# Transformer layer: gated rotary attention and ternary feed-forward with low-rank update

A Trainium2 kernel in raw Bass, and a series of changes to it. Each change is traced through the code, then its result is given.

The kernel runs two batches of 2048 positions through grouped-query attention with rotary embeddings and an output gate, then through a squared-ReLU feed-forward block whose weights are reduced to ternary values plus a gated low-rank term. A setup phase builds those weights once, and each batch then runs a front of seven query and key projections, a loop over four query chunks with four head pairs of sixteen key steps each, and a closing feed-forward loop. The tensor engine computes projections, scores, the products behind the row maxima and sums into the PSUM tensors `sc`, `mx`, `ob` and `misc`; the scalar engine takes exponentials and copies banks out; the vector and pool engines do reductions, rotary arithmetic and gating; the sync engine issues the transfers. Every engine has its own instruction stream, and counting semaphores order the streams. The helper `done` adds the four increments with which most of those semaphores are primed.

## The inputs

The reference program's inputs, by name, type and shape:

~~~text
L0_attn_hidden_states: float32 [2, 2048, 256]
L0_attn_Wq: float32 [256, 1024]
L0_attn_Wk: float32 [256, 128]
L0_attn_Wv: float32 [256, 128]
L0_attn_Wo: float32 [512, 256]
L0_ffn_fast_b: float32 [16, 16]
L0_ffn_w_fc: float32 [1024, 256]
L0_ffn_w_proj: float32 [256, 1024]
L0_ffn_u: float32 [1024, 16]
L0_ffn_v: float32 [16, 256]
L0_ffn_gate: float32 []
~~~

## The kernel

This version passes the check below. Parts that the changes do not touch are left out, as marked.

~~~python
from contextlib import ExitStack
import numpy as np
import concourse.bass as bass
from concourse import mybir
F32 = mybir.dt.float32
F32R = mybir.dt.float32r
ALU = mybir.AluOpType
ACT = mybir.ActivationFunctionType
AX_X = mybir.AxisListType.X
P = 128
BATCH, SEQ, HID = 2, 2048, 256
HEADS, KVH, D = 8, 2, 64
ROT = D // 4
FFN, RANK = 1024, 16
EPS = 1e-5
CHUNK = 512
NCH = SEQ // CHUNK
PAIRS = HEADS // 2
UNITS = NCH * PAIRS
STEPS = SEQ // P
HC = HID // P
KEYCH = SEQ // CHUNK
TILES = CHUNK // P
MAXES = 2 * TILES * KEYCH
JT = FFN // P
STAGES = NCH + UNITS
RING = 4
SLOTS = 4
LEAD = 12
HEAD = 12
RECIP_STEPS = (4, 6, 8, 10)
PARTS = len(RECIP_STEPS)
AHEAD = 3
PRIME = 4
def done(n):
    return n + PRIME
def attention_steps(eng, emit):
    for k in range(HEAD):
        emit(0, k)
    with eng.Fori(0, NCH - 1) as c:
        for k in range(HEAD, HEAD + PAIRS * STEPS):
            emit(c, k)
    for k in range(HEAD, PAIRS * STEPS):
        emit(NCH - 1, k)
def first(c, p):
    return isinstance(c, int) and c == 0 and p == 0
def exists(c, p, ahead):
    return not (isinstance(c, int) and c == NCH - 1 and p + ahead >= PAIRS)
def layer_kernel(nc, x, xT, wq, wk, wv, wo, fast_bT, w_fc, w_proj, uT, v_lr, gate, tables, ident_in, out):
    ctx = ExitStack()
    with ctx:
        def sb(name, shape, dt=F32):
            return ctx.enter_context(nc.sbuf_tensor(name, shape, dt))
        def ps(name, shape):
            return ctx.enter_context(nc.psum_tensor(name, shape, F32))
        def sem(name):
            return ctx.enter_context(nc.semaphore(name))
# ... lines 58 to 111 left out
        wfc_w = og[:, 4:8, :].rearrange("p a (b c) -> p (a b) c", c=HID)
        wp_nat = og[:, 8:12, :].rearrange("p (a b) c -> p a (b c)", a=HC)
        wp_w = og[:, 12:16, :].rearrange("p (a b) c -> p a (b c)", a=HC)
        spare = oge[:, :, :].rearrange("p a n -> p (a n)")
        uT_sb = spare[0:RANK, 0:FFN]
        v_lr_sb = spare[0:RANK, FFN:FFN + HID]
        bv_sb = spare[0:RANK, FFN + HID:FFN + 2 * HID]
        fbT_sb = maxp[0:RANK, 0, 0:RANK]
        sc = ps("sc", [P, 4, CHUNK])
        mx = ps("mx", [P, 2, CHUNK])
        ob = ps("ob", [P, CHUNK])
        misc = ps("misc", [P, CHUNK])
        ffn_loaded = sem("ffn_loaded")
        weights_loaded = sem("weights_loaded")
        setup_pe = sem("setup_pe")
        setup_act = sem("setup_act")
        setup_dve = sem("setup_dve")
        ones_set = sem("ones_set")
        rot_cleared = sem("rot_cleared")
        xT_loaded = sem("xT_loaded")
        tables_loaded = [sem(f"tables_loaded{i}") for i in range(SLOTS)]
        rot_placed = [sem(f"rot_placed{i}") for i in range(SLOTS)]
        placed = [sem(f"placed{i}") for i in range(SLOTS)]
        m_placed = sem("m_placed")
        xres_loaded = sem("xres_loaded")
# ... lines 137 to 150 left out
        PE_SEMS = [q_ready, v_ready, max_ready, mt_ready, scores_ready, pv_done, den_ready, gate_ready,
# ... lines 152 to 163 left out
        ACT_SEMS = [q_copied, v_copied, *rounded, probs_ready, gate_copied, o_copied, attn_copied,
# ... lines 165 to 179 left out
        DVE_SEMS = [maxed, max8_done, m_copied, sum_b, den_used, recip_done, ln_chain, res_done, sq_split, y2_summed,
# ... lines 181 to 186 left out
        POOL_SEMS = [sum_a, og_step, squared, *rope_step, *low_done]
# ... lines 188 to 190 left out
        FRONT = [("q", 0, 0, "dve"), ("k", 0, 1, "pool"), ("k", 1, 2, "dve"), ("k", 2, 3, "pool"),
                 ("k", 3, 0, "pool"), ("q", 1, 1, "pool"), ("q", 2, 0, "pool")]
        PRO = len(FRONT)
        per_batch = [sum(f[2] == slot for f in FRONT) + (UNITS - AHEAD + slot) // 2 * (slot < 2) for slot in range(SLOTS)]
        def front(s):
            return FRONT[s][2], sum(f[2] == FRONT[s][2] for f in FRONT[:s])
        def behind(p, c):
            slot = (p + 1) % 2
            return slot, sum(f[2] == slot for f in FRONT) + c * (PAIRS // 2) + p // 2
        def uses(stage, b):
            return b * per_batch[stage[0]] + stage[1]
        def placed_before(stage, b, more=0):
            slot, local = stage
            local = local + more
            k_at = [f[0] for f in FRONT if f[2] == slot].index("k")
            k_counted = not isinstance(local, int) or local > k_at
            return 96 + 96 * local - 32 * k_counted + b * (96 * per_batch[slot] - 32)
        def rope(eng, stage, b):
            slot, i = stage[0], uses(stage, b)
            eng.wait_ge(rot_placed[slot], 32 * (i + 1))
            eng.wait_ge(tables_loaded[slot], 16 * (i + 1))
            eng.tensor_tensor(raw[slot], raw[slot], table[slot][:, 0, :], ALU.mult).then_inc(rope_step[slot], 1)
            eng.tensor_tensor(rot[slot], rot[slot], table[slot][:, 1, :], ALU.mult).then_inc(rope_step[slot], 1)
        def rope_add(eng, stage, b):
            slot, i = stage[0], uses(stage, b)
            eng.wait_ge(rope_step[slot], done(3 * i + 2))
            eng.tensor_tensor(raw[slot], raw[slot], rot[slot], ALU.add).then_inc(rope_step[slot], 1)
        def rope_low(eng, stage, b):
            slot, i = stage[0], uses(stage, b)
            eng.wait_ge(rounded[slot], done(i + 1))
            eng.wait_ge(placed[slot], placed_before(stage, b))
            eng.tensor_tensor(low[slot], raw[slot], high[slot].bitcast(F32), ALU.subtract).then_inc(low_done[slot], 1)
        def add_exponentials(eng, ops, b, c, k, hd, summed):
            p, t = k // STEPS, k % STEPS
            n = (b * UNITS + c * PAIRS) * STEPS + k
            cols = slice(hd * CHUNK, (hd + 1) * CHUNK)
            total, part = acc[:, p % 2, cols], probs[:, k % RING, cols]
            if t == 1:
                eng.wait_ge(probs_ready, done(n + 1))
                eng.wait_ge(den_ready, done(b * UNITS + c * PAIRS + p - 1))
                ops.tensor_tensor(total, probs[:, (k - 1) % RING, cols], part, ALU.add).then_inc(summed, 2)
            elif t > 1:
                eng.wait_ge(probs_ready, done(n + 1))
                eng.wait_ge(summed, done(n))
                ops.tensor_tensor(total, total, part, ALU.add).then_inc(summed, 1)
        FRONT_BANKS = [misc, ob]
        MAX_PAIRS = [mx[:, :, :], sc[:, 2:4, :]]
        ROTARY_ROWS = slice(0, P, 4)
        block = ctx.enter_context(nc.Block())
        @block.sync
        def _(sp):
            sp.sem_inc(m_placed, 16)
            sp.sem_inc(y_stored, 16)
            for slot in range(SLOTS):
                sp.sem_inc(placed[slot], 96)
            for dst, src in (
                    (ident[:, :], ident_in), (gate_sb[:, :], gate), (uT_sb, uT), (v_lr_sb, v_lr), (fbT_sb, fast_bT),
                    (wfc_nat, w_fc.rearrange("(j p) c -> p j c", p=P)),
                    (wp_nat, w_proj.rearrange("(h p) j -> p h j", p=P))):
                sp.dma_start(dst, src).then_inc(ffn_loaded, 16)
            sp.dma_start(xT_sb[:, :, :], xT_v[:, :, 0:SEQ]).then_inc(xT_loaded, 16)
            for dst, src in (
                    (wqg_sb[:, :, :], wq.rearrange("(h p) n -> p h n", p=P)),
                    (wk_sb[:, :, :], wk.rearrange("(h p) n -> p h n", p=P)),
                    (wv_sb[:, :, :], wv.rearrange("(h p) n -> p h n", p=P)),
                    (wo_sb[:, :, :], wo.rearrange("(h p) n -> p h n", p=P))):
                sp.dma_start(dst, src).then_inc(weights_loaded, 16)
            def load_tables(stage, b, chunk, rows=slice(None)):
                slot = stage[0]
                sp.wait_ge(low_done[slot], done(uses(stage, b)))
                sp.dma_start(table[slot][rows], tables[rows, bass.ds(chunk, 1), :, :].rearrange("p a b n -> p (a b) n"))\
                  .then_inc(tables_loaded[slot], 16)
            def swap_rows(stage, number, b):
                slot = stage[0]
                sp.wait_ge(q_copied, done(b * STAGES + number + 1))
                for to, frm in ((0, 4), (4, 0)):
                    sp.dma_start(rot[slot][to::8], raw[slot][frm::8]).then_inc(rot_placed[slot], 16)
            def place(stage, b, targets):
                slot = stage[0]
                sp.wait_ge(low_done[slot], done(uses(stage, b) + 1))
                for part, hd, dst in targets:
                    src = raw_words(part[slot][hd * D:(hd + 1) * D])
                    if len(dst.shape) == 3:
                        src = src.unsqueeze(1).broadcast_to([D, 2, CHUNK])
                    sp.dma_start(raw_words(dst), src).then_inc(placed[slot], 16)
            def k_targets(n):
                keys = slice(n * CHUNK, (n + 1) * CHUNK)
                return [t for g in range(KVH) for t in ((high, g, kab[0:D, :, g, keys]), (low, g, ka[D:P, g, keys]))]
            def q_targets(slot):
                return [t for hd in range(2) for t in (
                    (high, hd, qa[0:D, slot, hd, :]), (high, hd, qa[D:P, slot, hd, :]), (low, hd, qb[0:D, slot, hd, :]))]
            def place_max(b, c, p):
                sp.wait_ge(m_copied, done(b * UNITS + c * PAIRS + p + 1))
                sp.dma_start(raw_words(qb[D:D + 1, p % PAIRS, :, :]), raw_words(mrow[:, :])).then_inc(m_placed, 16)
            def step(b):
                def emit(c, k):
                    p, t = k // STEPS, k % STEPS
                    unit = b * UNITS + c * PAIRS + p
                    if t == 2 and has_q(c, p):
                        load_tables(behind(p, c), b, c + (p + AHEAD) // PAIRS, ROTARY_ROWS)
                    if t == 6 and has_q(c, p):
                        swap_rows(behind(p, c), PRO + c * PAIRS + p, b)
                    if t == 14 and has_q(c, p):
                        place(behind(p, c), b, q_targets((p + AHEAD) % PAIRS))
                    if t == 13 and exists(c, p, 1):
                        place_max(b, c, p + 1)
                return emit
            for slot in range(2):
                load_tables((slot, 0), 0, 0)
            with sp.Fori(0, BATCH) as b:
                sp.wait_ge(ones_set, 3)
                sp.wait_ge(y2_summed, done(b * NCH))
                def front_tables(s):
                    load_tables(front(s), b, FRONT[s][1] if FRONT[s][0] == "k" else 0,
                                ROTARY_ROWS if FRONT[s][2] < 2 else slice(None))
                def front_swap(s):
                    swap_rows(front(s), s, b)
                def front_place(s):
                    what, n = FRONT[s][0:2]
                    place(front(s), b, k_targets(n) if what == "k" else q_targets(n))
# ... lines 311 to 331 left out
                def load_residual(c):
                    n = b * NCH + c
                    if c == 0:
                        sp.wait_ge(og_step, done(2 * UNITS * (b + 1)))
                    sp.wait_ge(res_done, done(n * TILES))
                    sp.dma_start(xres, x_tiles[:, n, :, :]).then_inc(xres_loaded, 16)
                load_residual(0)
                with sp.If(b < BATCH - 1):
                    sp.wait_ge(gate_ready, done((b + 1) * UNITS))
                    sp.dma_start(xT_sb[:, :, :], xT_v[:, :, SEQ:2 * SEQ]).then_inc(xT_loaded, 16)
                    for slot in range(2):
                        sp.dma_start(table[slot][ROTARY_ROWS], tables[ROTARY_ROWS, 0, :, :])\
                          .then_inc(tables_loaded[slot], 16)
                load_residual(1)
                for c in range(NCH):
                    n = b * NCH + c
                    sp.wait_ge(post_done, done(n + 1))
                    sp.dma_start(out_tiles[:, n, :, :], yout).then_inc(y_stored, 16)
                    if c + 2 < NCH:
                        load_residual(c + 2)
            sp.wait_ge(y_stored, 16 * (BATCH * NCH + 1))
        @block.tensor
        def _(pe):
            for s in PE_SEMS:
                pe.sem_inc(s, PRIME)
            pe.wait_ge(ffn_loaded, 16 * 7)
            nc.tensor.matmul(misc[0:RANK, 0:HID], fbT_sb, v_lr_sb, start=True, stop=True).then_inc(setup_pe, 1)
            pe.wait_ge(setup_act, 1)
            for j in range(JT):
                mm = nc.tensor.matmul(sc[:, j // 2, (j % 2) * HID:(j % 2 + 1) * HID],
                                      uT_sb[:, j * P:(j + 1) * P], bv_sb, start=True, stop=True)
            mm.then_inc(setup_pe, 1)
            pe.wait_ge(setup_dve, 1)
            banks = [mx[:, 0, :], mx[:, 1, :], ob[:, :], misc[:, :]]
            for h in range(HC):
                for j in range(JT):
                    tr = nc.tensor.transpose(banks[2 * h + j // 4][:, (j % 4) * P:(j % 4 + 1) * P],
                                             wfc_w[:, j, h * P:(h + 1) * P], ident[:, :])
            tr.then_inc(setup_pe, 1)
            pe.wait_ge(setup_dve, 2)
            for j in range(JT):
                for h in range(HC):
                    tr = nc.tensor.transpose(sc[:, j // 2, (j % 2) * HID + h * P:(j % 2) * HID + (h + 1) * P],
                                             wp_w[:, h, j * P:(j + 1) * P], ident[:, :])
            pe.wait_ge(setup_act, 2)
            pe.wait_ge(ones_set, 3)
            for i in range(2):
                mm = nc.tensor.matmul(misc[i * D:(i + 1) * D, 0:HID], ones[:, :], wp_scale[:, :],
                                      start=True, stop=True)
            mm.then_inc(setup_pe, 1)
            pe.wait_ge(setup_act, 3)
            def project(w, col, chunk, semaphore, bank=misc):
                for h in range(HC):
                    mm = nc.tensor.matmul(bank[:, :], w[:, h, col:col + P],
                                          xT_sb[:, h, bass.ds(chunk * CHUNK, CHUNK)],
                                          start=(h == 0), stop=(h == HC - 1))
                mm.then_inc(semaphore, 1)
# ... lines 389 to 397 left out
            def row_max(b, c, p, j):
# ... lines 399 to 404 left out
                nc.tensor.matmul(mx[:, j % 2, :], qa[:, p % PAIRS, hd, st * P:(st + 1) * P],
                                 ka[:, p % PAIRS // 2, kc * CHUNK:(kc + 1) * CHUNK],
                                 start=True, stop=True).then_inc(max_ready, 1)
            def max_transpose(b, c, p):
                pe.wait_ge(max8_done, done(b * UNITS + c * PAIRS + p + 1))
                nc.tensor.transpose(misc[0:2 * TILES, 0:P], max8[:, :], ident[:, :]).then_inc(mt_ready, 1)
            def scores(b, c, k):
                p, t = k // STEPS, k % STEPS
# ... lines 413 to 436 left out
            def denominators(b, c, p):
                unit = b * UNITS + c * PAIRS + p
                pe.wait_ge(sum_a, done((unit + 1) * STEPS))
                pe.wait_ge(sum_b, done((unit + 1) * STEPS))
                for hd in range(2):
                    mm = nc.tensor.matmul(misc[hd * D:(hd + 1) * D, :], ones[:, :],
                                          acc[:, p % 2, hd * CHUNK:(hd + 1) * CHUNK], start=True, stop=True)
                mm.then_inc(den_ready, 1)
            def step(b):
                def emit(c, k):
                    p, t = k // STEPS, k % STEPS
                    unit = b * UNITS + c * PAIRS + p
                    def look_ahead(j):
                        ahead = 1 + j // MAXES
                        if exists(c, p, ahead):
                            row_max(b, c, p + ahead, j % MAXES)
                    if not (isinstance(c, int) and c == NCH - 1 and k == PAIRS * STEPS - 1):
                        scores(b, c, k + 1)
                    look_ahead(LEAD + 2 * t)
                    if t % 2 == 0:
                        look_ahead(LEAD + 2 * t + 1)
                    if t % 2:
                        weighted_v(b, c, k - 1)
                        weighted_v(b, c, k)
                    if t == 1 and not first(c, p):
                        pe.wait_ge(gate_copied, done(unit))
                        denominators(b, c, p - 1)
                    if t == 5 and has_q(c, p):
                        if first(c, p):
                            pe.wait_ge(m_copied, done(unit + 1))
                        else:
                            pe.wait_ge(den_used, done(unit))
                        project(wqg_sb, (p + AHEAD) % PAIRS * P, c + (p + AHEAD) // PAIRS, q_ready)
                    if t == 11 and exists(c, p, 1):
                        if has_q(c, p):
                            pe.wait_ge(q_copied, done(b * STAGES + c * PAIRS + PRO + p + 1))
                        else:
                            pe.wait_ge(den_used, done(unit))
                        max_transpose(b, c, p + 1)
                    if t == 13:
                        if exists(c, p, 1):
                            pe.wait_ge(m_copied, done(unit + 2))
                        else:
                            pe.wait_ge(den_used, done(unit))
                        project(wqg_sb, HEADS * D + p % PAIRS * P, c, gate_ready)
                    if t % 2:
                        look_ahead(LEAD + 2 * t + 1)
                return emit
            def output_projection(n, c):
                pe.wait_ge(attn_copied, done(n * HC))
                for h in range(HC):
                    for p in range(PAIRS):
                        mm = nc.tensor.matmul(sc[:, h, :], wo_sb[:, p, h * P:(h + 1) * P],
                                              og[:, c * PAIRS + p, :], start=(p == 0), stop=(p == PAIRS - 1))
                    mm.then_inc(attn_ready, 1)
# ... lines 492 to 500 left out
            def x1_transposes(n, x1):
                pe.wait_ge(x1_done, done((n + 1) * TILES))
                pe.wait_ge(relu_done, done(n * JT))
                for h in range(HC):
                    for i in range(TILES):
                        tr = nc.tensor.transpose(mx[:, h, i * P:(i + 1) * P], x1[:, i, h * P:(h + 1) * P], ident[:, :])
                    tr.then_inc(x1t_ready, 1)
# ... lines 508 to 529 left out
            with pe.Fori(0, BATCH) as b:
# ... lines 531 to 533 left out
                def front_project(s):
                    what, n = FRONT[s][0:2]
                    if s >= 2:
                        pe.wait_ge(q_copied, done(b * STAGES + s - 1))
                    if what == "k":
                        project(wk_sb, 0, n, q_ready, FRONT_BANKS[s % 2])
                    else:
                        project(wqg_sb, n * P, 0, q_ready, FRONT_BANKS[s % 2])
                def front_maxima(n):
                    s = [f[0:2] for f in FRONT].index(("k", n))
                    if n == 0:
                        pe.wait_ge(placed[0], placed_before(front(0), b, 1))
                    pe.wait_ge(placed[FRONT[s][2]], placed_before(front(s), b, 1))
                    for i in range(TILES * n, TILES * (n + 1)):
                        pe.wait_ge(maxed, done(b * UNITS * MAXES + 2 * max(i - 1, 0)))
                        for half in range(2):
                            hd, st = i % TILES // 2, i % 2 * 2 + half
# ... lines 551 to 564 left out
                for j in range(4):
                    row_max(b, 0, 1, j)
                pe.wait_ge(q_copied, done(b * STAGES + PRO))
                max_transpose(b, 0, 0)
                for j in range(4, LEAD):
# ... lines 570 to 585 left out
                        if c + 2 == NCH - 1:
                            pe.wait_ge(og_step, done(2 * UNITS * (b + 1)))
                        output_projection(first_n + c + 2, c + 2)
                    ffn_down(first_n + c, range(JT - 2))
                    if c + 1 < NCH:
                        x1_transposes(first_n + c + 1, x1s[(c + 1) % 2])
                    ffn_down(first_n + c, range(JT - 2, JT))
        @block.scalar
        def _(act):
            for s in ACT_SEMS:
                act.sem_inc(s, PRIME)
            act.wait_ge(setup_pe, 1)
            nc.scalar.copy(bv_sb, misc[0:RANK, 0:HID]).then_inc(setup_act, 1)
            act.wait_ge(setup_pe, 3)
            for h in range(HC):
                for q, bank in enumerate(([mx[:, 0, :], mx[:, 1, :]], [ob[:, :], misc[:, :]])[h]):
                    last = nc.scalar.copy(wfcT[:, h, q * CHUNK:(q + 1) * CHUNK], bank)
            last.then_inc(setup_act, 1)
            act.wait_ge(setup_pe, 4)
            for q in range(4):
                nc.scalar.copy(wpT[:, 2 * q:2 * q + 2, :], sc[:, q, :].rearrange("p (a c) -> p a c", a=2))
            last = nc.scalar.copy(wp_scale[:, :], misc[:, 0:HID])
            last.then_inc(setup_act, 1)
            def copy_stage(stage, number, b, in_front=False):
                slot = stage[0]
                if slot >= 2:
                    act.wait_ge(rot_cleared, b + 1)
                act.wait_ge(q_ready, done(b * STAGES + number + 1))
                act.wait_ge(low_done[slot], done(uses(stage, b)))
                bank = FRONT_BANKS[number % 2] if in_front else misc
                nc.scalar.copy(raw[slot], bank[:, :]).then_inc(q_copied, 1)
            def round_stage(stage, b):
                slot = stage[0]
                if slot >= 2:
                    act.wait_ge(y_stored, 16 * (NCH * b + 1))
                act.wait_ge(rope_step[slot], done(3 * uses(stage, b) + 3))
                act.wait_ge(placed[slot], placed_before(stage, b))
                nc.scalar.copy(high[slot], raw[slot]).then_inc(rounded[slot], 1)
            def copy_v(g, b):
                act.wait_ge(v_ready, done(b * TILES + g + 1))
                nc.scalar.copy(v_sb[:, g * TILES:(g + 1) * TILES, :],
                               sc[:, g % 2, :].rearrange("p (a c) -> p a c", a=TILES)).then_inc(v_copied, 1)
            def copy_o(b, c, p):
                unit = b * UNITS + c * PAIRS + p
                act.wait_ge(pv_done, done((unit + 1) * STEPS))
                act.wait_ge(og_step, done(2 * unit))
                nc.scalar.copy(o_sb, ob[:, :]).then_inc(o_copied, 1)
            def step(b):
                def emit(c, k):
                    p, t = k // STEPS, k % STEPS
                    unit = b * UNITS + c * PAIRS + p
                    n = (b * UNITS + c * PAIRS) * STEPS + k
                    act.wait_ge(scores_ready, done(n + 1))
                    act.wait_ge(pv_done, done(n + 1 - RING))
                    act.wait_ge(sum_a, done(n + 1 - RING))
                    act.wait_ge(sum_b, done(n + 1 - RING))
                    nc.scalar.activation(probs[:, k % RING, :].rearrange("p (h n) -> p h n", h=2),
                                         sc[:, 2 * (k % 2):2 * (k % 2) + 2, :], ACT.Exp,
                                         scale=float(D) ** -0.5).then_inc(probs_ready, 1)
                    if t == 0 and not first(c, p):
                        copy_o(b, c, p - 1)
                    if t == 6 and has_q(c, p):
                        copy_stage(behind(p, c), PRO + c * PAIRS + p, b)
                    if t == 14:
                        act.wait_ge(gate_ready, done(unit + 1))
                        act.wait_ge(og_step, done(2 * unit))
                        nc.scalar.activation(e_sb, misc[:, :], ACT.Exp, scale=-1.0)
                        nc.scalar.copy(g_sb, misc[:, :]).then_inc(gate_copied, 1)
                    if t == 11 and has_q(c, p):
                        round_stage(behind(p, c), b)
                return emit
            def copy_attention(n):
                act.wait_ge(tr_ready, done(2 * n))
                for h in range(HC):
                    act.wait_ge(attn_ready, done(n * HC + h + 1))
                    nc.scalar.copy(attnT[:, h, :], sc[:, h, :]).then_inc(attn_copied, 1)
            def deviation(count):
                act.wait_ge(var_ready, done(count + 1))
                nc.scalar.activation(std[:, :], var_eps[:, :], ACT.Sqrt).then_inc(std_done, 1)
            def copy_x1(n):
                act.wait_ge(ffn1_ready, done(n * JT))
                for h in range(HC):
                    act.wait_ge(x1t_ready, done(n * HC + h + 1))
                    nc.scalar.copy(x1T[:, h, :], mx[:, h, :]).then_inc(x1t_copied, 1)
            def relu(n, j):
                act.wait_ge(sq_split, done(n * JT + j + 1 - len(relu_ring)))
                act.wait_ge(ffn1_ready, done(n * JT + j + 1))
                nc.scalar.activation(relu_ring[j % 4], mx[:, j % 2, :], ACT.Relu).then_inc(relu_done, 1)
            def round_square(n, j):
                if j == 0:
                    act.wait_ge(ffn2_ready, done(2 * n))
                act.wait_ge(squared, done(n * JT + j + 1))
                nc.scalar.copy(sq_high[:, j, :], relu_ring[j % 4]).then_inc(sq_rounded, 1)
            with act.Fori(0, BATCH) as b:
                act.wait_ge(y2_summed, done(b * NCH))
                def front_copy(s):
                    copy_stage(front(s), s, b, True)
                def front_round(s):
                    round_stage(front(s), b)
                for s in range(SLOTS):
                    front_copy(s)
                front_round(0)
                front_copy(4)
                front_round(1)
                front_round(2)
                copy_v(0, b)
                copy_v(1, b)
                front_copy(5)
                front_round(3)
                front_round(4)
                copy_v(2, b)
                front_copy(6)
                copy_v(3, b)
                front_round(5)
                front_round(6)
                attention_steps(act, step(b))
                copy_o(b, NCH - 1, PAIRS - 1)
                copy_attention(b * NCH)
                deviation(2 * b * NCH)
                copy_attention(b * NCH + 1)
                for c in range(NCH):
                    n = b * NCH + c
                    copy_x1(n)
                    for j in range(JT + 1):
                        if j < JT:
                            relu(n, j)
                        if j >= 1:
# ... lines 713 to 721 left out
        def _(pool):
            for s in POOL_SEMS:
                pool.sem_inc(s, PRIME)
            def gated(b, c, p):
                unit = b * UNITS + c * PAIRS + p
                pool.wait_ge(recip_done, done(PARTS * (unit + 1)))
                nc.gpsimd.tensor_tensor(e_sb, e_sb, g_sb, ALU.mult).then_inc(og_step, 1)
                pool.wait_ge(og_step, done(2 * unit + 1))
                pool.wait_ge(o_copied, done(unit + 1))
                nc.gpsimd.tensor_tensor(og[:, c * PAIRS + p, :], o_sb, e_sb, ALU.mult)\
                  .then_inc(og_step, 1)
            def step(b):
                def emit(c, k):
                    p, t = k // STEPS, k % STEPS
                    add_exponentials(pool, nc.gpsimd, b, c, k, 0, sum_a)
                    if t == 11 and not first(c, p):
                        gated(b, c, p - 1)
                    if t == 7 and has_q(c, p):
                        rope(nc.gpsimd, behind(p, c), b)
                    if t == 8 and has_q(c, p):
                        rope_add(nc.gpsimd, behind(p, c), b)
                    if t == 12 and has_q(c, p):
                        rope_low(nc.gpsimd, behind(p, c), b)
                return emit
            with pool.Fori(0, BATCH) as b:
                pool.wait_ge(y_stored, 16 * (NCH * b + 1))
                for s in range(PRO):
                    if FRONT[s][3] == "pool":
                        rope(nc.gpsimd, front(s), b)
                        rope_add(nc.gpsimd, front(s), b)
                        rope_low(nc.gpsimd, front(s), b)
                attention_steps(pool, step(b))
                gated(b, NCH - 1, PAIRS - 1)
                with pool.Fori(0, NCH) as c:
                    n = b * NCH + c
                    for j in range(JT):
                        pool.wait_ge(relu_done, done(n * JT + j + 1))
                        square = relu_ring[j % 4]
                        nc.gpsimd.tensor_tensor(square, square, square, ALU.mult).then_inc(squared, 1)
        @block.vector
        def _(dve):
            for s in DVE_SEMS:
                dve.sem_inc(s, PRIME)
            nc.vector.memset(kb[D:D + 1, :, :].bitcast(F32), 1.0).then_inc(ones_set, 1)
            nc.vector.memset(rot_sb[:, :, :], 0.0).then_inc(ones_set, 1)
            nc.vector.memset(ones[:, :], 1.0).then_inc(ones_set, 1)
            chain = [0]
            def link(ins):
                chain[0] += 1
                ins.then_inc(ln_chain, 1)
                dve.wait_ge(ln_chain, done(chain[0]))
            full, half, neg = scales[:, 0, :], scales[:, 1, :], scales[:, 2, :]
            dve.wait_ge(ffn_loaded, 16 * 7)
            nc.vector.tensor_reduce(full[:, 0:JT], wfc_nat, AX_X, ALU.add, apply_absolute_value=True)
            link(nc.vector.tensor_reduce(full[:, JT:JT + HC], wp_nat, AX_X, ALU.add, apply_absolute_value=True))
            nc.vector.tensor_scalar(full[:, 0:JT], full[:, 0:JT], 1.0 / HID, 1e-5, ALU.mult, ALU.max)
            link(nc.vector.tensor_scalar(full[:, JT:JT + HC], full[:, JT:JT + HC], 1.0 / FFN, 1e-5, ALU.mult, ALU.max))
            nc.vector.tensor_scalar(half, full, 0.5, None, ALU.mult)
            link(nc.vector.tensor_scalar(neg, full, -0.5, None, ALU.mult))
            def ternary(dst, w, q):
                times = (full[:, q:q + 1], ALU.mult) if q < JT else (None, ALU.bypass)
                nc.vector.tensor_scalar(dst, w, half[:, q:q + 1], times[0], ALU.is_gt, times[1])
                return nc.vector.tensor_scalar(w, w, neg[:, q:q + 1], times[0], ALU.is_lt, times[1])
            for j in range(JT):
                last = ternary(wfc_w[:, j, :], wfc_nat[:, j, :], j)
            for h in range(HC):
                last = ternary(wp_w[:, h, :], wp_nat[:, h, :], JT + h)
                last = nc.vector.tensor_scalar(wp_scale[:, h * P:(h + 1) * P], ident[:, :],
                                               full[:, JT + h:JT + h + 1], None, ALU.mult)
            link(last)
            link(nc.vector.tensor_tensor(wfc_w, wfc_w, wfc_nat, ALU.subtract))
            dve.wait_ge(setup_pe, 2)
            for j in range(JT):
                last = nc.vector.scalar_tensor_tensor(
                    out=wfc_w[:, j, :], in0=sc[:, j // 2, (j % 2) * HID:(j % 2 + 1) * HID],
                    scalar=gate_sb[:, 0:1], in1=wfc_w[:, j, :], op0=ALU.mult, op1=ALU.add)
            last.then_inc(setup_dve, 1)
            nc.vector.tensor_tensor(wp_w, wp_w, wp_nat, ALU.subtract).then_inc(setup_dve, 1)
            def reduce_max(b, c, p, j):
                unit = b * UNITS + c * PAIRS + p
                if j == 0:
                    dve.wait_ge(max8_done, done(unit - 1))
                dve.wait_ge(max_ready, done(unit * MAXES + j + 1))
                column = j % (2 * TILES) * KEYCH + j // (2 * TILES)
                nc.vector.tensor_reduce(maxp[:, p % 2, column:column + 1], mx[:, j % 2, :], AX_X, ALU.max)\
                  .then_inc(maxed, 1)
            def final_max(b, c, p):
                unit = b * UNITS + c * PAIRS + p
                dve.wait_ge(maxed, done((unit + 1) * MAXES))
                dve.wait_ge(mt_ready, done(unit))
                nc.vector.tensor_reduce(max8[:, :], maxp[:, p % 2, :].rearrange("p (q k) -> p q k", k=KEYCH),
                                        AX_X, ALU.max).then_inc(max8_done, 1)
            def copy_max(b, c, p):
                unit = b * UNITS + c * PAIRS + p
                dve.wait_ge(mt_ready, done(unit + 1))
                dve.wait_ge(m_placed, 16 * (unit + 1))
                nc.vector.tensor_scalar(mrow[:, :], misc[0:2 * TILES, 0:P], -1.0, None, ALU.mult)\
                  .then_inc(m_copied, 1)
            def fold_denominator(b, c, p):
                unit = b * UNITS + c * PAIRS + p
                dve.wait_ge(den_ready, done(unit + 1))
                dve.wait_ge(gate_copied, done(unit + 1))
                nc.vector.scalar_tensor_tensor(out=e_sb, in0=e_sb, scalar=1.0, in1=misc[:, :],
                                               op0=ALU.add, op1=ALU.mult).then_inc(den_used, 1)
            def reciprocal(b, c, p, q):
                unit, cols = b * UNITS + c * PAIRS + p, slice(q * CHUNK // PARTS, (q + 1) * CHUNK // PARTS)
                if q == 0:
                    dve.wait_ge(den_used, done(unit + 1))
                nc.vector.reciprocal(e_sb[:, cols], e_sb[:, cols]).then_inc(recip_done, 1)
            def step(b):
                def emit(c, k):
                    p, t = k // STEPS, k % STEPS
                    def look_ahead(j):
                        ahead = 1 + j // MAXES
                        if exists(c, p, ahead):
                            reduce_max(b, c, p + ahead, j % MAXES)
                            if j == MAXES - 1:
                                final_max(b, c, p + 1)
                    look_ahead(LEAD + 2 * t)
                    if t % 2 == 0:
                        look_ahead(LEAD + 2 * t + 1)
                    add_exponentials(dve, nc.vector, b, c, k, 1, sum_b)
                    if t == 2 and not first(c, p):
                        fold_denominator(b, c, p - 1)
                    if t in RECIP_STEPS and not first(c, p):
                        reciprocal(b, c, p - 1, RECIP_STEPS.index(t))
                    if t % 2:
                        look_ahead(LEAD + 2 * t + 1)
                    if t == 12 and exists(c, p, 1):
                        copy_max(b, c, p + 1)
                return emit
            LN_LINKS = 2 * TILES + 2
            setup_links = chain[0]
            def variances(count, src):
                base = setup_links + count * LN_LINKS
                end = TILES - 1
# ... lines 858 to 866 left out
                nc.vector.tensor_scalar_add(var_eps[:, end:TILES], mv[:, end:TILES, 1], EPS).then_inc(var_ready, 1)
            def normalise(count, src, dst, signal):
                dve.wait_ge(std_done, done(count + 1))
                nc.vector.reciprocal(rstd[:, :], std[:, :]).then_inc(ln_chain, 1)
                dve.wait_ge(ln_chain, done(setup_links + (count + 1) * LN_LINKS))
                for i in range(TILES):
                    last = nc.vector.tensor_scalar(dst[:, i, :], src[:, i, :], mv[:, i, 0:1], rstd[:, i:i + 1],
                                                   ALU.subtract, ALU.mult)
                    if signal is not None:
                        last.then_inc(signal, 1)
                return last
            def first_norm(n, c, count):
                dve.wait_ge(xres_loaded, 16 * (n + 1))
                for i in range(TILES):
                    if i % 2 == 0:
                        dve.wait_ge(tr_ready, done(2 * n + i // 2 + 1))
                    nc.vector.tensor_tensor(y1[:, i, :], sc[:, 2 + i // 2, (i % 2) * HID:(i % 2 + 1) * HID],
                                            xres[:, i, :], ALU.add).then_inc(res_done, 1)
                dve.wait_ge(res_done, done((n + 1) * TILES))
                variances(count, y1)
                normalise(count, y1, x1s[c % 2], x1_done)
            def second_sum(n, c, count):
                for i in range(TILES):
                    if i % 2 == 0:
                        dve.wait_ge(ffn2_ready, done(2 * n + i // 2 + 1))
                    bank = (ob if i < 2 else misc)[:, (i % 2) * HID:(i % 2 + 1) * HID]
                    nc.vector.tensor_tensor(y2[:, i, :], bank, wp_scale[:, :], ALU.mult).then_inc(y2_done, 1)
                for i in range(TILES):
                    dve.wait_ge(y2_done, done(n * TILES + i + 1))
                    last = nc.vector.tensor_tensor(y2[:, i, :], y2[:, i, :], x1s[c % 2][:, i, :], ALU.add)
                last.then_inc(y2_summed, 1)
                dve.wait_ge(y2_summed, done(n + 1))
                variances(count, y2)
            def second_norm(n, count):
                dve.wait_ge(y_stored, 16 * (n + 1))
                normalise(count, y2, yout, None).then_inc(post_done, 1)
            def split_square(n, j):
                dve.wait_ge(sq_rounded, done(n * JT + j + 1))
                nc.vector.tensor_tensor(sq_low[:, j, :], relu_ring[j % 4], sq_high[:, j, :].bitcast(F32),
                                        ALU.subtract).then_inc(sq_split, 1)
            with dve.Fori(0, BATCH) as b:
                nc.vector.memset(probs[:, 3, :], 0.0).then_inc(rot_cleared, 1)
                def front_reduce(i):
                    dve.wait_ge(max_ready, done(b * UNITS * MAXES + 2 * (i + 1)))
                    column = i % TILES * 2 * KEYCH + i // TILES
                    nc.vector.tensor_reduce(maxp[:, 0, column:column + KEYCH + 1:KEYCH], MAX_PAIRS[i % 2], AX_X, ALU.max)\
                      .then_inc(maxed, 2)
# ... lines 914 to 945 left out
                second_norm((b + 1) * NCH - 1, count + 2 * NCH - 1)
def has_q(c, p):
    return not (isinstance(c, int) and c == NCH - 1 and p >= 1)
def raw_words(ap):
    return ap.bitcast(F32)
def head_order():
    half, rest = ROT // 2, list(range(ROT, D))
    order = []
    for i in range(half):
        order += [i] + rest[6 * i:6 * i + 3] + [half + i] + rest[6 * i + 3:6 * i + 6]
    return np.array(order)
# ... lines 957 to 965 left out
def kernel(**inputs):
# ... lines 967 to 981 left out
    aps = {k: nc.dram_tensor(f"in_{k}", v.shape, mybir.dt.from_np(v.dtype), kind="ExternalInput").ap()
           for k, v in arrays.items()}
    out = nc.dram_tensor("out_y", (BATCH * SEQ, HID), F32, kind="ExternalOutput").ap()
# ... lines 985 to 988 left out
~~~

## The check

Each version is built for the chip and then run in the instruction-level simulator with its race detector on. The run must end, and the outputs must be finite and agree with the reference within bounds. A version can fail by a data race (a PSUM bank conflict among them), a semaphore race, a deadlock, NaN or inf, wrong values, a read of memory that it has not written, or a refusal by the build. The simulator fills memory that was never written with NaN and refuses most reads of bytes that still belong to an earlier tile.

## Change 1, to the kernel above

~~~diff
--- before.py
+++ after.py
@@ -354,7 +354,7 @@
         def _(pe):
             for s in PE_SEMS:
                 pe.sem_inc(s, PRIME)
-            pe.wait_ge(ffn_loaded, 16 * 7)
+            pe.wait_ge(ffn_loaded, 16 * 6)
             nc.tensor.matmul(misc[0:RANK, 0:HID], fbT_sb, v_lr_sb, start=True, stop=True).then_inc(setup_pe, 1)
             pe.wait_ge(setup_act, 1)
             for j in range(JT):
~~~

The change lowers the tensor engine's opening wait on `ffn_loaded` from `16 * 7` to `16 * 6`, while seven loads still increment that semaphore. Two things are to be checked: whether `fbT_sb` and `v_lr_sb` have fully landed when the first matmul into `misc` reads them, and whether the later tensor-engine reads of `uT_sb` and `ident` are ordered after their own loads.

`fbT_sb` and `v_lr_sb` are the fifth and fourth of seven loads that `sp` issues with `.then_inc(ffn_loaded, 16)`, so the semaphore ends at 7 × 16 = 112. The tensor engine now passes at `16 * 6` = 96, and the matmul that reads both buffers is its next instruction. The Trainium skill, in "DMA: Bandwidth & Descriptors", says that transfers sharing a semaphore may fill its count with a later transfer's increments before an earlier one has landed. Loads 1 to 6 make 96, and so do loads 2 to 7. The wait does not determine which loads it has seen, and either buffer may be the missing one: a semaphore race.

The transposes with `ident` follow `pe.wait_ge(setup_dve, 1)`, which the vector engine raises after its own wait for `16 * 7`, so that read is ordered. Between the opening wait and the matmuls with `uT_sb` the only further wait is `pe.wait_ge(setup_act, 1)`. The copy that raises it waits for `setup_pe`, which the first matmul raised, so `uT_sb` rests on the same open wait.

Verdict: it fails with a semaphore race.

Result: the version failed with a semaphore race.

~~~text
SemaphoreRace: PE (I-448) waits for semaphore $100 ffn_loaded >= 96, which can be met by SP (I-58) (incremented it to 16), SP (I-59) (incremented it to 32), SP (I-60) (incremented it to 48), SP (I-61) (incremented it to 64), SP (I-62) (incremented it to 80), SP (I-63) (incremented it to 96) and also by SP (I-59) (incremented it to 32), SP (I-60) (incremented it to 48), SP (I-61) (incremented it to 64), SP (I-62) (incremented it to 80), SP (I-63) (incremented it to 96), SP (I-64) (incremented it to 112): on hardware the wait may pass after either.
~~~

## Change 2, to the kernel above

~~~diff
--- before.py
+++ after.py
@@ -646,7 +646,7 @@
                         copy_o(b, c, p - 1)
                     if t == 6 and has_q(c, p):
                         copy_stage(behind(p, c), PRO + c * PAIRS + p, b)
-                    if t == 14:
+                    if t == 10:
                         act.wait_ge(gate_ready, done(unit + 1))
                         act.wait_ge(og_step, done(2 * unit))
                         nc.scalar.activation(e_sb, misc[:, :], ACT.Exp, scale=-1.0)
@@ -677,27 +677,17 @@
                 act.wait_ge(squared, done(n * JT + j + 1))
                 nc.scalar.copy(sq_high[:, j, :], relu_ring[j % 4]).then_inc(sq_rounded, 1)
             with act.Fori(0, BATCH) as b:
-                act.wait_ge(y2_summed, done(b * NCH))
-                def front_copy(s):
-                    copy_stage(front(s), s, b, True)
-                def front_round(s):
-                    round_stage(front(s), b)
-                for s in range(SLOTS):
-                    front_copy(s)
-                front_round(0)
-                front_copy(4)
-                front_round(1)
-                front_round(2)
-                copy_v(0, b)
-                copy_v(1, b)
-                front_copy(5)
-                front_round(3)
-                front_round(4)
-                copy_v(2, b)
-                front_copy(6)
-                copy_v(3, b)
-                front_round(5)
-                front_round(6)
+                act.wait_ge(post_done, done(b * NCH))
+                copy_stage(front(0), 0, b)
+                copy_stage(front(1), 1, b)
+                for s in range(2, PRO - 1):
+                    copy_v(s - 2, b)
+                    copy_stage(front(s), s, b)
+                    round_stage(front(s - 2), b)
+                round_stage(front(PRO - 3), b)
+                round_stage(front(PRO - 2), b)
+                copy_stage(front(PRO - 1), PRO - 1, b)
+                round_stage(front(PRO - 1), b)
                 attention_steps(act, step(b))
                 copy_o(b, NCH - 1, PAIRS - 1)
                 copy_attention(b * NCH)
@@ -734,11 +724,11 @@
                 def emit(c, k):
                     p, t = k // STEPS, k % STEPS
                     add_exponentials(pool, nc.gpsimd, b, c, k, 0, sum_a)
-                    if t == 11 and not first(c, p):
+                    if t == 7 and not first(c, p):
                         gated(b, c, p - 1)
-                    if t == 7 and has_q(c, p):
+                    if t == 8 and has_q(c, p):
                         rope(nc.gpsimd, behind(p, c), b)
-                    if t == 8 and has_q(c, p):
+                    if t == 9 and has_q(c, p):
                         rope_add(nc.gpsimd, behind(p, c), b)
                     if t == 12 and has_q(c, p):
                         rope_low(nc.gpsimd, behind(p, c), b)
~~~

The change moves the scalar engine's gate step to `t == 10`, rewrites its front sequence around `post_done`, and shifts `gated`, `rope` and `rope_add` on the pool engine. Two things are to be checked: whether each front `copy_stage` reads the bank that `front_project` wrote, and whether `gate_ready` can reach `done(unit + 1)` while the scalar engine waits for it at `t == 10`.

`front_project(s)` writes `FRONT_BANKS[s % 2]`: `misc` for even `s`, `ob` for odd. The new calls, such as `copy_stage(front(1), 1, b)`, omit the fourth argument, so `in_front` is `False` and `bank` is `misc` for every stage. Copy 1 thus reads `misc`, although projection 1 went to `ob`. `front_project(2)`, a `wk_sb` projection into `misc`, waits for `q_copied` at `done(b * STAGES + 1)`, which copy 0 alone satisfies. In batch 0, the tensor engine's write of `misc` and copy 1's read of it are unordered. The Trainium skill's PSUM page makes such a same-bank access by two engines a collision that corrupts reads.

The gate step is a second fault. At `t == 10` the scalar engine has issued exponentials only through step 10. The gate projection at `t == 13` waits for `m_copied` at `done(unit + 2)`; the vector engine's `copy_max` at `t == 12` follows a wait for step 12's `probs_ready`. That circle deadlocks, but the front runs before `attention_steps`, so the collision is met first.

Verdict: it fails with a data race.

Result: the version failed with a data race.

~~~text
PsumBankConflict: PSUM bank conflict (core 0): PE WRITE(misc) and the earlier Activation READ(misc) both use PSUM bank 7, partitions 0-31, and nothing orders them: the earlier instruction is Activation instruction #12 and engine PE is only synchronized with Activation instructions through #11. Two engines may not access one 2048-byte PSUM bank within the same 32-partition quadrant at the same time, reads included and whether or not their bytes overlap (here partitions 0-127 on Activation and 0-127 on PE): the bank is one single-ported RAM per partition and the hardware does not arbitrate. On trn2 the NEFF runs to completion and NRT reports TRAINIUM_NC_ERROR_TYPE_PSUM_COLLISION (NRT_EXEC_COMPLETED_WITH_ERR, code 1004), a colliding read can return corrupted data and a colliding Activation or DVE write is mostly dropped; measured for every pairing of a PE write, an Activation read or write and a DVE read or write in one block, clean across quadrants and across banks. Order the two with a semaphore wait, or put them on different banks. (neuron-cc's scheduler fences such pairs, in a pass concourse does not run; Tile serializes the accesses to each PSUM bank.)
[cut]
~~~

## Change 3, to the kernel above

~~~diff
--- before.py
+++ after.py
@@ -121,6 +121,7 @@
         mx = ps("mx", [P, 2, CHUNK])
         ob = ps("ob", [P, CHUNK])
         misc = ps("misc", [P, CHUNK])
+        wfc_loaded = sem("wfc_loaded")
         ffn_loaded = sem("ffn_loaded")
         weights_loaded = sem("weights_loaded")
         setup_pe = sem("setup_pe")
@@ -243,9 +244,9 @@
             sp.sem_inc(y_stored, 16)
             for slot in range(SLOTS):
                 sp.sem_inc(placed[slot], 96)
+            sp.dma_start(wfc_nat, w_fc.rearrange("(j p) c -> p j c", p=P)).then_inc(wfc_loaded, 16)
             for dst, src in (
-                    (ident[:, :], ident_in), (gate_sb[:, :], gate), (uT_sb, uT), (v_lr_sb, v_lr), (fbT_sb, fast_bT),
-                    (wfc_nat, w_fc.rearrange("(j p) c -> p j c", p=P)),
+                    (fbT_sb, fast_bT), (v_lr_sb, v_lr), (gate_sb[:, :], gate), (uT_sb, uT), (ident[:, :], ident_in),
                     (wp_nat, w_proj.rearrange("(h p) j -> p h j", p=P))):
                 sp.dma_start(dst, src).then_inc(ffn_loaded, 16)
             sp.dma_start(xT_sb[:, :, :], xT_v[:, :, 0:SEQ]).then_inc(xT_loaded, 16)
@@ -354,7 +355,7 @@
         def _(pe):
             for s in PE_SEMS:
                 pe.sem_inc(s, PRIME)
-            pe.wait_ge(ffn_loaded, 16 * 7)
+            pe.wait_ge(ffn_loaded, 16 * 6)
             nc.tensor.matmul(misc[0:RANK, 0:HID], fbT_sb, v_lr_sb, start=True, stop=True).then_inc(setup_pe, 1)
             pe.wait_ge(setup_act, 1)
             for j in range(JT):
@@ -595,7 +596,7 @@
             for s in ACT_SEMS:
                 act.sem_inc(s, PRIME)
             act.wait_ge(setup_pe, 1)
-            nc.scalar.copy(bv_sb, misc[0:RANK, 0:HID]).then_inc(setup_act, 1)
+            nc.scalar.activation(bv_sb, misc[0:RANK, 0:HID], ACT.Copy, scale=gate_sb[0:RANK, 0:1]).then_inc(setup_act, 1)
             act.wait_ge(setup_pe, 3)
             for h in range(HC):
                 for q, bank in enumerate(([mx[:, 0, :], mx[:, 1, :]], [ob[:, :], misc[:, :]])[h]):
@@ -771,32 +772,40 @@
                 ins.then_inc(ln_chain, 1)
                 dve.wait_ge(ln_chain, done(chain[0]))
             full, half, neg = scales[:, 0, :], scales[:, 1, :], scales[:, 2, :]
-            dve.wait_ge(ffn_loaded, 16 * 7)
-            nc.vector.tensor_reduce(full[:, 0:JT], wfc_nat, AX_X, ALU.add, apply_absolute_value=True)
-            link(nc.vector.tensor_reduce(full[:, JT:JT + HC], wp_nat, AX_X, ALU.add, apply_absolute_value=True))
-            nc.vector.tensor_scalar(full[:, 0:JT], full[:, 0:JT], 1.0 / HID, 1e-5, ALU.mult, ALU.max)
-            link(nc.vector.tensor_scalar(full[:, JT:JT + HC], full[:, JT:JT + HC], 1.0 / FFN, 1e-5, ALU.mult, ALU.max))
-            nc.vector.tensor_scalar(half, full, 0.5, None, ALU.mult)
-            link(nc.vector.tensor_scalar(neg, full, -0.5, None, ALU.mult))
-            def ternary(dst, w, q):
-                times = (full[:, q:q + 1], ALU.mult) if q < JT else (None, ALU.bypass)
-                nc.vector.tensor_scalar(dst, w, half[:, q:q + 1], times[0], ALU.is_gt, times[1])
-                return nc.vector.tensor_scalar(w, w, neg[:, q:q + 1], times[0], ALU.is_lt, times[1])
+            def thresholds(cols, w, count):
+                link(nc.vector.tensor_reduce(full[:, cols], w, AX_X, ALU.add, apply_absolute_value=True))
+                link(nc.vector.tensor_scalar(full[:, cols], full[:, cols], 1.0 / count, 1e-5, ALU.mult, ALU.max))
+                nc.vector.tensor_scalar(half[:, cols], full[:, cols], 0.5, None, ALU.mult)
+                link(nc.vector.tensor_scalar(neg[:, cols], full[:, cols], -0.5, None, ALU.mult))
+            def below(dst, w, q):
+                return nc.vector.tensor_scalar(dst, w, neg[:, q:q + 1], None, ALU.is_lt)
+            def above_less_below(dst, w, q):
+                return nc.vector.scalar_tensor_tensor(out=dst, in0=w, scalar=half[:, q:q + 1], in1=dst,
+                                                      op0=ALU.is_gt, op1=ALU.subtract)
+            dve.wait_ge(wfc_loaded, 16)
+            thresholds(slice(0, JT), wfc_nat, HID)
             for j in range(JT):
-                last = ternary(wfc_w[:, j, :], wfc_nat[:, j, :], j)
-            for h in range(HC):
-                last = ternary(wp_w[:, h, :], wp_nat[:, h, :], JT + h)
-                last = nc.vector.tensor_scalar(wp_scale[:, h * P:(h + 1) * P], ident[:, :],
-                                               full[:, JT + h:JT + h + 1], None, ALU.mult)
+                last = below(wfc_w[:, j, :], wfc_nat[:, j, :], j)
             link(last)
-            link(nc.vector.tensor_tensor(wfc_w, wfc_w, wfc_nat, ALU.subtract))
+            for j in range(JT):
+                last = above_less_below(wfc_w[:, j, :], wfc_nat[:, j, :], j)
+            link(last)
             dve.wait_ge(setup_pe, 2)
             for j in range(JT):
                 last = nc.vector.scalar_tensor_tensor(
-                    out=wfc_w[:, j, :], in0=sc[:, j // 2, (j % 2) * HID:(j % 2 + 1) * HID],
-                    scalar=gate_sb[:, 0:1], in1=wfc_w[:, j, :], op0=ALU.mult, op1=ALU.add)
+                    out=wfc_w[:, j, :], in0=wfc_w[:, j, :], scalar=full[:, j:j + 1],
+                    in1=sc[:, j // 2, (j % 2) * HID:(j % 2 + 1) * HID], op0=ALU.mult, op1=ALU.add)
             last.then_inc(setup_dve, 1)
-            nc.vector.tensor_tensor(wp_w, wp_w, wp_nat, ALU.subtract).then_inc(setup_dve, 1)
+            dve.wait_ge(ffn_loaded, 16 * 6)
+            thresholds(slice(JT, JT + HC), wp_nat, FFN)
+            for h in range(HC):
+                last = below(wp_w[:, h, :], wp_nat[:, h, :], JT + h)
+                nc.vector.tensor_scalar(wp_scale[:, h * P:(h + 1) * P], ident[:, :],
+                                        full[:, JT + h:JT + h + 1], None, ALU.mult)
+            link(last)
+            for h in range(HC):
+                last = above_less_below(wp_w[:, h, :], wp_nat[:, h, :], JT + h)
+            last.then_inc(setup_dve, 1)
             def reduce_max(b, c, p, j):
                 unit = b * UNITS + c * PAIRS + p
                 if j == 0:
~~~

The change gives the `wfc_nat` load its own semaphore `wfc_loaded`, applies `gate_sb` when `bv_sb` is copied, and rebuilds the ternary weight setup around `thresholds`, `below` and `above_less_below`. Two things are to be checked: whether `gate_sb` has landed before the activation reads it as its scale, and whether every vector read of `full`, `half`, `neg`, `wfc_w` and `wp_w` follows the completed write.

Six loads now increment `ffn_loaded`, `gate_sb` among them, for a total of 96. The tensor engine waits for `16 * 6`, all of it, before the matmul that raises `setup_pe` to 1. The scalar engine reads `gate_sb` after `act.wait_ge(setup_pe, 1)`, so the gate has landed.

`wfc_loaded` has one load and a wait for 16; `wp_nat` and `ident` are read after the full 96. In `thresholds`, `link` waits for the reduction, the scaled `full` and `neg`. `half` is issued before `neg` on the same engine, so the wait for `neg` covers the write of `half` too. The eight `below` writes of `wfc_w` are linked before `above_less_below` reads them, and those eight before the final multiply by `full`. For `wp_w`, `last` is the second `below`, and its link precedes both reads. The tensor engine transposes `wfc_w` after `setup_dve` 1 and `wp_w` after 2, each raised by the last write of its buffer. The gate moved from the vector step to `bv_sb`, so it is still applied once.

Verdict: it passes the check.

Result: the version passed the check.

## Change 4, on top of change 3

~~~diff
--- before.py
+++ after.py
@@ -596,7 +596,7 @@
             for s in ACT_SEMS:
                 act.sem_inc(s, PRIME)
             act.wait_ge(setup_pe, 1)
-            nc.scalar.activation(bv_sb, misc[0:RANK, 0:HID], ACT.Copy, scale=gate_sb[0:RANK, 0:1]).then_inc(setup_act, 1)
+            nc.scalar.copy(bv_sb, misc[0:RANK, 0:HID]).then_inc(setup_act, 1)
             act.wait_ge(setup_pe, 3)
             for h in range(HC):
                 for q, bank in enumerate(([mx[:, 0, :], mx[:, 1, :]], [ob[:, :], misc[:, :]])[h]):
~~~

The change replaces the scalar-engine activation that writes `bv_sb` with scale `gate_sb` by a plain copy from `misc`. Two things are to be checked: whether `setup_act` still orders the write of `bv_sb` before the matmuls with `uT_sb` that read it, and whether the low-rank term added into `wfc_w` is multiplied by the gate exactly once.

The plain copy keeps `.then_inc(setup_act, 1)`, and the tensor engine still executes `pe.wait_ge(setup_act, 1)` before the eight matmuls of `uT_sb` with `bv_sb`. The increment belongs to the instruction that writes `bv_sb`, so the write is complete when those matmuls read it. The order holds.

The low-rank term takes four steps. The first matmul forms the product of `fbT_sb` and `v_lr_sb` in `misc`; the scalar engine moves it to `bv_sb`; `uT_sb` times `bv_sb` lands in `sc`; the vector engine adds `sc` into `wfc_w`. In the version it starts from, that last step is `in0=wfc_w`, `scalar=full[:, j:j + 1]`, `in1=sc`, with `op0=ALU.mult` and `op1=ALU.add`. Its scalar is the ternary scale, and `sc` is only added.

The gate sat in the activation's `scale=gate_sb[0:RANK, 0:1]`, which this diff removes. The term is now multiplied by the gate zero times, so all eight blocks of `wfc_w` hold an ungated update. The feed-forward output is wrong.

Verdict: it gives wrong values.

Result: the version gave wrong values.

~~~text
output 0 (2, 2048, 256): relative error 2.622e-01 (under 2e-2 is asked for); farthest at (1, 208, 36): -2.021859884262085 for 1.4539307355880737
~~~

## Change 5, to the kernel above

~~~diff
--- before.py
+++ after.py
@@ -595,7 +595,7 @@
             for s in ACT_SEMS:
                 act.sem_inc(s, PRIME)
             act.wait_ge(setup_pe, 1)
-            nc.scalar.copy(bv_sb, misc[0:RANK, 0:HID]).then_inc(setup_act, 1)
+            nc.scalar.activation(bv_sb, misc[0:RANK, 0:HID], ACT.Copy, scale=gate_sb[0:RANK, 0:1]).then_inc(setup_act, 1)
             act.wait_ge(setup_pe, 3)
             for h in range(HC):
                 for q, bank in enumerate(([mx[:, 0, :], mx[:, 1, :]], [ob[:, :], misc[:, :]])[h]):
~~~

The change replaces the plain copy that writes `bv_sb` by an activation that also multiplies by `gate_sb[0:RANK, 0:1]`. Two things are to be checked: whether the low-rank term that reaches `wfc_w` through `sc` is multiplied by the gate exactly once, and whether `gate_sb` has landed before the scalar engine reads it after its wait on `setup_pe`.

The low-rank product of `fbT_sb` and `v_lr_sb` lands in `misc`. The new activation computes scale times input, so `bv_sb` holds the gate g times that product. The matmuls of `uT_sb` with `bv_sb` are linear and carry g into `sc`. The vector engine then runs `scalar_tensor_tensor` with `in0=sc[...]`, `scalar=gate_sb[:, 0:1]`, `op0=ALU.mult` and `op1=ALU.add`, which multiplies `sc` by the gate again before adding `wfc_w`. The count of gate factors is two: the term reaches `wfc_w` scaled by g × g in place of g, in all eight `j` blocks. The feed-forward weights, and with them the output, take wrong values.

The load of `gate_sb` is one of seven that raise `ffn_loaded` to 112. The tensor engine waits for `16 * 7` before the matmul that raises `setup_pe`, and the scalar engine reads the gate after `act.wait_ge(setup_pe, 1)`. The gate has landed when it is read, so there is no race; the arithmetic alone is at fault.

Verdict: it gives wrong values.

Result: the version gave wrong values.

~~~text
output 0 (2, 2048, 256): relative error 1.238e+00 (under 2e-2 is asked for); farthest at (1, 1744, 252): 4.337090015411377 for -1.7988563776016235
~~~

## Change 6, on top of change 3

~~~diff
--- before.py
+++ after.py
@@ -244,9 +244,9 @@
             sp.sem_inc(y_stored, 16)
             for slot in range(SLOTS):
                 sp.sem_inc(placed[slot], 96)
-            sp.dma_start(wfc_nat, w_fc.rearrange("(j p) c -> p j c", p=P)).then_inc(wfc_loaded, 16)
             for dst, src in (
-                    (fbT_sb, fast_bT), (v_lr_sb, v_lr), (gate_sb[:, :], gate), (uT_sb, uT), (ident[:, :], ident_in),
+                    (ident[:, :], ident_in), (gate_sb[:, :], gate), (uT_sb, uT), (v_lr_sb, v_lr), (fbT_sb, fast_bT),
+                    (wfc_nat, w_fc.rearrange("(j p) c -> p j c", p=P)),
                     (wp_nat, w_proj.rearrange("(h p) j -> p h j", p=P))):
                 sp.dma_start(dst, src).then_inc(ffn_loaded, 16)
             sp.dma_start(xT_sb[:, :, :], xT_v[:, :, 0:SEQ]).then_inc(xT_loaded, 16)
~~~

The change moves the `wfc_nat` load back into the list of loads that increment `ffn_loaded` and restores that list's earlier order. Two things are to be checked: whether the waits for `16 * 6` on `ffn_loaded` cover every buffer read after them, and whether some instruction raises `wfc_loaded` to the 16 that the vector engine waits for.

The list now holds seven loads, each with `.then_inc(ffn_loaded, 16)`, for a total of 112. The tensor engine still opens with `pe.wait_ge(ffn_loaded, 16 * 6)`, which is 96. Loads complete independently of issue order, so loads 1 to 6 satisfy it, and so do loads 2 to 7. The matmul behind the wait reads `fbT_sb` and `v_lr_sb`, and the scalar engine reads `gate_sb` after the `setup_pe` increment of that matmul. Any of the three may be the load still in flight. Two different sets of increments meet the same wait, which is a semaphore race.

`wfc_loaded` was raised by the load line that the diff deletes, and the list raises `ffn_loaded` only. The vector engine's `dve.wait_ge(wfc_loaded, 16)` therefore sees 0 of 16, `setup_dve` never rises, and the tensor engine would stop at `pe.wait_ge(setup_dve, 1)`. That deadlock is a second fault. The race is met first, because the tensor engine passes its opening wait long before every engine has come to rest.

Verdict: it fails with a semaphore race.

Result: the version failed with a semaphore race.

~~~text
SemaphoreRace: PE (I-448) waits for semaphore $101 ffn_loaded >= 96, which can be met by SP (I-58) (incremented it to 16), SP (I-59) (incremented it to 32), SP (I-60) (incremented it to 48), SP (I-61) (incremented it to 64), SP (I-62) (incremented it to 80), SP (I-63) (incremented it to 96) and also by SP (I-59) (incremented it to 32), SP (I-60) (incremented it to 48), SP (I-61) (incremented it to 64), SP (I-62) (incremented it to 80), SP (I-63) (incremented it to 96), SP (I-64) (incremented it to 112): on hardware the wait may pass after either.
~~~
